# Transformer: linear attention, cross attention, six local-attention layers with gated feed-forward

A Trainium2 kernel in raw Bass, and a series of changes to it. Each change is traced through the code, then its result is given.

The kernel keeps 16 batches of a 128 by 128 activation in `x` and runs five engine programs that are ordered only by hand-written semaphores. A linear-attention phase and a cross-attention phase come first, then six layers of windowed attention in quarter steps, each followed by a feed-forward part over four groups of four batches. In the feed-forward part the tensor engine's `shifted` writes `bank[0]`, the vector and scalar engines fill the two halves of `lnz`, and `norm` feeds `front_T`, `take_T_ff`, `split`, `hidden` and `down`, after which `back` adds `bank[6]` to `x`. Weights such as `w2` have one buffer each, which the sync engine reloads for the next layer once a semaphore says that the current layer has used it. A last addition of the copy kept in `ybuf` and a last normalisation give the output.

## The inputs

The reference program's inputs, by name, type and shape:

~~~text
x: float32 [16, 128, 128]
ctx_2048: float32 [16, 77, 256]
L0_attn_gamma: float32 [128]
L0_attn_beta: float32 [128]
L0_attn_Wqkv: float32 [128, 384]
L0_attn_Wout: float32 [128, 128]
L0_xattn_Wq: float32 [128, 1024]
L0_xattn_Wkv: float32 [256, 2048]
L0_xattn_null_kv: float32 [2, 64]
L0_xattn_Wout: float32 [1024, 128]
L0_xattn_ln_scale: float32 [128]
L0_xattn_ln_bias: float32 [128]
L0_ffn_Wqkv: float32 [6, 128, 3072]
L0_ffn_q_scale: float32 [6, 64]
L0_ffn_k_scale: float32 [6, 64]
L0_ffn_Wo: float32 [6, 1024, 128]
L0_ffn_ln_g: float32 [6, 128]
L0_ffn_ln_b: float32 [6, 128]
L0_ffn_W1: float32 [6, 128, 682]
L0_ffn_b1: float32 [6, 682]
L0_ffn_W2: float32 [6, 341, 128]
L0_ffn_b2: float32 [6, 128]
~~~

## The kernel

This version passes the check below. Parts that the changes do not touch are left out, as marked.

~~~python
from contextlib import ExitStack
import numpy as np
import concourse.bass as bass
from concourse import mybir
F32 = mybir.dt.float32
F32R = mybir.dt.float32r
BF16 = mybir.dt.bfloat16
ALU = mybir.AluOpType
ACT = mybir.ActivationFunctionType
AX = mybir.AxisListType
P = 128
B = 16
D = 128
H = 16
DH = 64
INNER = H * DH
CTX = 256
CK = CTX // P
M = 77
NULLK = M + 1
HD = D // H
LAYERS = 6
FF = 341
FB = 3
WINDOW = 32
HQ = 4
QUARTERS = H // HQ
QW = HQ * DH
G = 4
GROUPS = B // G
PER = 2 * QUARTERS
OUTER = B // 2
STEPS = B * QUARTERS
CREDIT = 8
MASKED = -1e30
FBLK = [(j * P, min(P, FF - j * P)) for j in range(FB)]
class At:
    def __init__(self, i, k):
        self.s = i * PER + k
        self.batch = i * 2 + k // QUARTERS
        self.two = i + k // PER
        self.q = k % QUARTERS
        self.pair = k % 2
        self.bpair = (k // QUARTERS) % 2
def quarter_steps(eng, body, tail):
    for k in range(PER):
        body(0, k, lambda lag: k - lag >= 0)
    with eng.Fori(1, OUTER) as i:
        for k in range(PER):
            body(i, k, lambda lag: True)
    for k in range(tail):
        body(OUTER, k, lambda lag: k - lag < 0)
def build(nc, t, out):
    ctx = ExitStack()
    with ctx:
        def sb(name, shape, dt=F32):
            return ctx.enter_context(nc.sbuf_tensor(name, shape, dt))
        def sem(name):
            return ctx.enter_context(nc.semaphore(name))
# ... lines 60 to 139 left out
        bank = [ctx.enter_context(nc.psum_tensor(f"bank{i}", [P, 512], F32)) for i in range(8)]
        QKB, TB_, SB_, PTB, VB, OB = bank[0:2], bank[2], bank[3:5], bank[5], bank[6], bank[7]
# ... lines 142 to 184 left out
        def step_sem(name):
            step_sems[name] = sem(name)
            return step_sems[name]
# ... lines 188 to 204 left out
        den_done = step_sem("den_done")
        rden_done = step_sem("rden_done")
        pr_done = step_sem("pr_done")
        pT_ps = step_sem("pT_ps")
        pT_done = step_sem("pT_done")
        v_ps = step_sem("v_ps")
        v_done = step_sem("v_done")
        o_ps = step_sem("o_ps")
        oT_done = step_sem("oT_done")
        y_ps = step_sem("y_ps")
        y_done = step_sem("y_done")
        post2 = sem("post2")
        kept = sem("kept")
        last_z = sem("last_z")
        tab_cos = sem("tab_cos")
        tab_done = sem("tab_done")
        wq_hi = sem("wq_hi")
        wq_split = sem("wq_split")
        w1_hi = sem("w1_hi")
        w1_split = sem("w1_split")
        f_shift = sem("f_shift")
        f_z = sem("f_z")
        f_z0 = sem("f_z0")
        f_b2 = sem("f_b2")
        f_T = sem("f_T")
        f_xT = sem("f_xT")
        f_hi = sem("f_hi")
        f_split = sem("f_split")
# ... lines 233 to 235 left out
        f_y = sem("f_y")
        f_x = sem("f_x")
        block = ctx.enter_context(nc.Block())
        def start_with_credit(eng, names, local=()):
            for n in names:
                eng.sem_inc(step_sems[n], CREDIT)
            for n in local:
                eng.sem_inc(step_sems[n], CREDIT + STEPS)
        class Phase:
            def __init__(self, local, base, bbase):
                self.local = local
                self.keys = P if local else NULLK
                self.base = base
                self.bbase = bbase
            def n(self, at, back=0):
                return at.s + (self.base + (CREDIT + 1 - back))
            def nb(self, at, back=0):
                return at.batch + (self.bbase + (CREDIT + 1 - back))
        def phase2():
            p = Phase(False, 0, 0)
            p.xb = 0
            return p
        def phase3(l):
            p = Phase(True, l * STEPS + STEPS, l * B + B)
            p.xb = l * (B + 1) + (B + 1)
            return p
        @block.sync
        def _(sp):
            xv = t["x"].rearrange("b p d -> p b d")
            for g in range(GROUPS):
                sp.dma_start(x[:, g * G:(g + 1) * G, :], xv[:, g * G:(g + 1) * G, :]).then_inc(ld_x, 16)
            col = lambda a: a.rearrange("(p o) -> p o", o=1)
            row = lambda a: a.rearrange("(o p) -> o p", o=1)
# ... lines 269 to 280 left out
            for dst, src in first:
                sp.dma_start(dst, src).then_inc(ld_c, 16)
            for r in range(2):
                for h in range(HQ):
                    sp.dma_start(vs2[M:M + 1, r, h * DH:(h + 1) * DH],
                                 t["L0_xattn_null_kv"][1:2, :]).then_inc(ld_c, 16)
            assert N_LD_C == len(first) + 2 * HQ
            def load_wq(l):
                for j in range(3):
                    sp.dma_start(wst[:, :, j * QW:(j + 1) * QW],
                                 t["L0_ffn_Wqkv"][l, :, j * INNER:(j + 1) * INNER]
                                 .rearrange("p (q n) -> p q n", q=QUARTERS)).then_inc(ld_wq, 16)
            def load_w1(l):
                sp.dma_start(w1st[:, :], t["L0_ffn_W1"][l]).then_inc(ld_w1, 16)
            def load_wo(l):
                sp.dma_start(wo[:, :, :], t["L0_ffn_Wo"][l].rearrange("(j p) n -> p j n", p=P)).then_inc(ld_wo, 16)
            def load_w2(l):
                sp.dma_start(w2[:, 0:2, :], t["L0_ffn_W2"][l, 0:2 * P, :].rearrange("(j p) n -> p j n", p=P)
                             ).then_inc(ld_w2, 16)
                sp.dma_start(w2[0:FF - 2 * P, 2, :], t["L0_ffn_W2"][l, 2 * P:FF, :]).then_inc(ld_w2, 16)
            def load_ctx(b, slot):
                sp.dma_start(cst[:, slot, :], t["ctx_2048"][b]).then_inc(ld_ctx[slot], 16)
            for b in range(2):
                load_ctx(b, b)
# ... lines 305 to 311 left out
            for dst, src in tables:
                sp.dma_start(dst, src).then_inc(ld_tab, 16)
            assert N_LD_TAB == len(tables)
            load_w1(0)
            load_wo(0)
            load_w2(0)
            with sp.Fori(0, OUTER) as i:
                for b in range(2):
                    sp.wait_ge(c_ps, i * 2 + (b + 1))
                    load_ctx((i * 2 + (b + 2)) % B, b)
            with sp.Fori(0, LAYERS) as l:
                sp.wait_ge(wq_split, l + 1)
                load_wq((l + 1) % LAYERS)
                sp.wait_ge(w1_split, l + 1)
                load_w1((l + 1) % LAYERS)
                sp.wait_ge(y_done, l * B + (2 * B + CREDIT))
                load_wo((l + 1) % LAYERS)
                sp.wait_ge(f_x, l * GROUPS + GROUPS)
                load_w2((l + 1) % LAYERS)
            ov = out.rearrange("b p d -> p b d")
            for g in range(GROUPS):
                sp.wait_ge(ln_out, LN_FINAL + g + 1)
                sp.dma_start(ov[:, g * G:(g + 1) * G, :], x[:, g * G:(g + 1) * G, :]).then_inc(st_out, 16)
            for b in range(2):
                sp.wait_ge(ld_ctx[b], 16 * (OUTER + 1))
            sp.wait_ge(ld_wq, 16 * 3 * (LAYERS + 1))
            sp.wait_ge(ld_w1, 16 * (LAYERS + 1))
            sp.wait_ge(ld_wo, 16 * (LAYERS + 1))
            sp.wait_ge(ld_w2, 16 * 2 * (LAYERS + 1))
            sp.wait_ge(st_out, 16 * GROUPS)
        @block.gpsimd
        def _(pool):
# ... lines 344 to 361 left out
            def rsqrt_of(count):
                pool.wait_ge(ln_var, count)
                pool.tensor_tensor(lnrs[:, :], lnvar[:, :], half[:, :], ALU.pow).then_inc(ln_rs, 1)
            with pool.Fori(0, 2 * GROUPS) as n:
                rsqrt_of(n + 1)
            def normalise(ph, at):
                pool.wait_ge(rden_done, ph.n(at))
                w = pr[:, at.pair, :, 0:ph.keys]
                pool.tensor_tensor(w, w, rden[:, at.pair, :].unsqueeze(2).to_broadcast([P, HQ, ph.keys]),
                                   ALU.mult).then_inc(pr_done, 1)
            def body2(i, k, live):
                if live(2):
                    normalise(phase2(), At(i, k - 2))
            quarter_steps(pool, body2, 2)
            with pool.Fori(0, 2 * GROUPS) as n:
                rsqrt_of(n + (LN_POST2 + 1))
            def split_wq(l):
                pool.wait_ge(wq_hi, l + 1)
                pool.tensor_tensor(wl[:, :, :], wst[:, :, :], wh[:, :, :].bitcast(F32), ALU.subtract
                                   ).then_inc(wq_split, 1)
            split_wq(0)
            with pool.Fori(0, LAYERS) as l:
                ph = phase3(l)
                pool.wait_ge(w1_hi, l + 1)
                pool.tensor_tensor(w1l[:, :], w1st[:, :], w1h[:, :].bitcast(F32), ALU.subtract).then_inc(w1_split, 1)
                def add(at):
                    pool.wait_ge(rot_done, ph.n(at))
                    pool.tensor_tensor(ta[:, at.pair, :], ta[:, at.pair, :], tb[:, at.pair, :], ALU.add
                                       ).then_inc(add_done, 1)
                def scale(at):
                    pool.wait_ge(rn_done, ph.n(at))
                    pool.wait_ge(add_done, ph.n(at))
                    pool.wait_ge(t_ps, ph.n(at, 2))
                    pool.tensor_tensor(qks[:, at.pair, :].rearrange("p (h d) -> p h d", d=DH),
                                       ta[:, at.pair, :].rearrange("p (h d) -> p h d", d=DH),
                                       rn[:, at.pair, :].unsqueeze(2).to_broadcast([P, 2 * HQ, DH]),
                                       ALU.mult).then_inc(qks_done, 1)
                def body(i, k, live):
                    if live(0):
                        add(At(i, k))
                    if live(2):
                        normalise(ph, At(i, k - 2))
                    if live(0):
                        scale(At(i, k))
                quarter_steps(pool, body, 2)
                with pool.Fori(0, GROUPS) as g:
                    rsqrt_of(l * GROUPS + g + (LN_FF + 1))
                    pool.wait_ge(f_z, l * GROUPS + g + 1)
                    pool.wait_ge(f_z0, l * GROUPS + g + 1)
                    pool.tensor_tensor(x[:, bass.ds(g * G, G), :], x[:, bass.ds(g * G, G), :],
                                       b2[:, bass.ds(l, 1), :].to_broadcast([P, G, D]), ALU.add).then_inc(f_b2, 1)
                split_wq(l + 1)
            with pool.Fori(0, GROUPS) as n:
                rsqrt_of(n + (LN_FINAL + 1))
        @block.vector
        def _(dve):
            dve.memset(v1[:, :, D:D + 1], 1.0).then_inc(dve_const, 1)
            dve.memset(kz[:], 0.0).then_inc(dve_const, 1)
            dve.memset(kz2[:], 0.0).then_inc(dve_const, 1)
            dve.memset(x[:, B:B + 1, :], 0.0).then_inc(dve_const, 1)
            dve.memset(lnbias[:], float(np.log(2.0 ** 8))).then_inc(dve_const, 1)
            start_with_credit(dve, ["kz_done", "mx_done", "sub_done", "den_done", "rden_done", "y_done"],
                              ["rot_done", "ssq_raw", "ssq_done"])
            dve.wait_ge(ld_c, 16 * N_LD_C)
            dve.wait_ge(dve_const, 5)
            for h in range(2):
                dve.tensor_copy(kz2[h * DH:(h + 1) * DH, :, :, h, M:NULLK].rearrange("p a b o -> p (a b) o"),
                                nullk[h * DH:(h + 1) * DH, :].unsqueeze(1).to_broadcast([DH, 4, 1])
                                ).then_inc(dve_const, 1)
            def norm(count, src, dst, eps, n=None):
                for j in range(G):
                    ins = dve.bn_stats(lnstat[:, j, :], src(j))
                ins.then_inc(ln_stats, 1)
                dve.wait_ge(ln_stats, count)
                dve.tensor_copy(lnseen[:, :], lnstat[:, 0, 0:1])
                for j in range(G):
                    ins = dve.bn_aggr(lnmv[:, j, :], lnstat[:, j, :])
                ins.then_inc(ln_mv, 1)
                dve.wait_ge(ln_mv, count)
                dve.tensor_scalar(lnvar[:, :].unsqueeze(2), lnmv[:, :, 1:2], eps, None, ALU.add
                                  ).then_inc(ln_var, 1)
                dve.wait_ge(ln_rs, count)
                for j in range(G):
                    ins = dve.tensor_scalar(dst(j), src(j), lnmv[:, j, 0:1], lnrs[:, j:j + 1],
                                            ALU.subtract, ALU.mult)
                ins.then_inc(ln_out, 1)
            def xg(g):
                return lambda j: x[:, bass.ds(g * G + j, 1), :].rearrange("p o d -> p (o d)")
            zg = lambda j: lnz[:, j, :]
            ng = lambda j: lnx[:, j, :]
            dve.wait_ge(ld_x, 16 * GROUPS)
            with dve.Fori(0, GROUPS) as g:
                norm(g * 2 + 1, xg(g), ng, 1e-5)
                dve.wait_ge(g_qkv, g + 1)
                for j in range(G):
# ... lines 457 to 459 left out
                for j in range(G):
                    ins = dve.scalar_tensor_tensor(qk1[:, j, :], bank[1 + j][:, 0:2 * D], 0.0, neg[:, j, :],
                                                   ALU.max, ALU.add)
                ins.then_inc(g_qk1, 1)
                dve.wait_ge(g_kv, g + 1)
# ... lines 465 to 470 left out
                for j in range(G):
                    o = bank[5 + j // 2][:, (j % 2) * 160:(j % 2) * 160 + D + H]
                    ins = dve.tensor_scalar(den1[:, j, :], o[:, D:D + H], 1e-6, None, ALU.add)
                ins.then_inc(g_den, 1)
                dve.wait_ge(g_den, g + 1)
# ... lines 476 to 484 left out
                dve.scalar_tensor_tensor(lnz[:, :, :], x[:, bass.ds(g * G, G), :], 2.0,
                                         bank[7][:, :].rearrange("p (j d) -> p j d", d=D),
                                         ALU.mult, ALU.add).then_inc(g_z, 1)
                dve.wait_ge(g_z, g + 1)
                norm(g * 2 + 2, zg, xg(g), 1e-5)
# ... lines 490 to 513 left out
            def row_sum(ph, at):
                dve.wait_ge(exp_done, ph.n(at))
                dve.tensor_reduce(den[:, at.pair, :], pr[:, at.pair, :, 0:ph.keys], AX.X, ALU.add
                                  ).then_inc(den_done, 1)
                dve.wait_ge(den_done, ph.n(at))
                dve.wait_ge(pr_done, ph.n(at, 2))
                dve.reciprocal(rden[:, at.pair, :], den[:, at.pair, :]).then_inc(rden_done, 1)
            def residual2(ph, at):
                dve.wait_ge(y_ps, ph.nb(at))
                dve.tensor_copy(ybuf[:, bass.ds(at.batch, 1), :].rearrange("p o d -> p (o d)"), VB[:, 256:384]
                                ).then_inc(y_done, 1)
            def body2(i, k, live):
# ... lines 526 to 546 left out
            quarter_steps(dve, body2, 4)
            with dve.Fori(0, GROUPS) as g:
                norm(g * 2 + (LN_POST2 + 1), lambda j: ybuf[:, bass.ds(g * G + j, 1), :].rearrange("p o d -> p (o d)"),
                     ng, 1e-6)
                dve.wait_ge(ln_out, g * 2 + (LN_POST2 + 1))
                dve.tensor_tensor(lnx[:, :, :], lnx[:, :, :], lns2[:, :].unsqueeze(1).to_broadcast([P, G, D]),
                                  ALU.mult).then_inc(post2, 1)
                dve.wait_ge(post2, g * 3 + 1)
                dve.tensor_tensor(lnz[:, :, :], lnx[:, :, :], lnb2[:, :].unsqueeze(1).to_broadcast([P, G, D]),
                                  ALU.add).then_inc(post2, 1)
                dve.wait_ge(post2, g * 3 + 2)
                dve.tensor_tensor(lnz[:, :, :], lnz[:, :, :], x[:, bass.ds(g * G, G), :], ALU.add
                                  ).then_inc(post2, 1)
                dve.wait_ge(post2, g * 3 + 3)
                norm(g * 2 + (LN_POST2 + 2), zg, xg(g), 1e-5)
            dve.wait_ge(ld_tab, 16 * N_LD_TAB)
            with dve.Fori(0, LAYERS) as l:
                ph = phase3(l)
                dve.wait_ge(f_x, l * GROUPS)
                sc = qks_all[:, bass.ds(l, 1), :, :].rearrange("p o a d -> p (o a) d")
                dve.tensor_copy(vec[:, :].unsqueeze(1), vec_all[:, bass.ds(l, 1), :])
                dve.tensor_tensor(rot_tab[:, 0, :, :], rot_cs[:, 0, :, :], sc, ALU.mult)
                dve.tensor_tensor(rot_tab[:, 1, :, 0:32], rot_cs[:, 1, :, 0:32], sc[:, :, 32:64], ALU.mult)
                dve.tensor_tensor(rot_tab[:, 1, :, 32:64], rot_cs[:, 1, :, 32:64], sc[:, :, 0:32], ALU.mult
                                  ).then_inc(tab_done, 1)
                dve.wait_ge(tab_done, l + 1)
                def rotate(at):
                    dve.wait_ge(sq_done, ph.n(at))
                    dve.wait_ge(qks_done, ph.n(at, 2))
                    src = QKB[at.pair][:, :].rearrange("p (a h d) -> p a h d", a=2, d=DH)
                    cosp = ta[:, at.pair, :].rearrange("p (a h d) -> p a h d", a=2, d=DH)
# ... lines 578 to 585 left out
                def norms(at):
                    dve.wait_ge(sq_done, ph.n(at))
                    dve.tensor_reduce(ssq[:, at.pair, :], sq[:, at.pair, :].rearrange("p (h d) -> p h d", d=DH),
                                      AX.X, ALU.add).then_inc(ssq_raw, 1)
                    dve.wait_ge(ssq_raw, ph.n(at))
                    dve.tensor_scalar(ssq[:, at.pair, :], ssq[:, at.pair, :], 1e-24, None, ALU.max
                                      ).then_inc(ssq_done, 1)
                def residual(at):
                    dve.wait_ge(y_ps, ph.nb(at))
                    xb = x[:, bass.ds(at.batch, 1), :].rearrange("p o d -> p (o d)")
                    dve.tensor_tensor(xb, xb, VB[:, 256:384], ALU.add).then_inc(y_done, 1)
                def body(i, k, live):
                    if live(4) and At(i, k - 4).q == 3:
# ... lines 599 to 604 left out
                    if live(2):
                        row_sum(ph, At(i, k - 2))
                    if live(0) and k % QUARTERS == 3:
                        nxt = At(i, k + 1)
                        xT_split(ph, nxt, nxt.batch + (ph.xb + 1))
                xT_split(ph, At(0, 0), ph.xb + 1)
                quarter_steps(dve, body, 4)
                def front(g):
                    c = l * GROUPS + g + 1
                    dve.wait_ge(f_shift, c)
                    dve.tensor_copy(lnz[:, :, 64:128], bank[0][:, 0:G * 64].rearrange("p (j d) -> p j d", d=64)
                                    ).then_inc(f_z, 1)
                    dve.wait_ge(f_z, c)
                    dve.wait_ge(f_z0, c)
                    norm(l * GROUPS + g + (LN_FF + 1), zg, ng, 1e-5)
                def split(g):
                    c = l * GROUPS + g + 1
                    dve.wait_ge(f_xT, c)
                    dve.tensor_copy(xfTh[:, :, :], xfT[:, :, :]).then_inc(f_hi, 1)
                    dve.wait_ge(f_hi, c)
                    dve.tensor_tensor(xfTl[:, :, :], xfT[:, :, :], xfTh[:, :, :].bitcast(F32), ALU.subtract
                                      ).then_inc(f_split, 1)
                def back(g):
                    for j, (c0, cn) in enumerate(FBLK):
                        dve.wait_ge(f_gel, (l * GROUPS + g) * FB + (j + 1))
                        dve.scalar_tensor_tensor(hT[0:cn, j, :], bank[2 + 2 * (j % 2)][0:cn, :],
                                                 b1a[0:cn, j:j + 1], gel[0:cn, j % 2, :],
                                                 ALU.add, ALU.mult).then_inc(f_h, 1)
                    dve.wait_ge(f_y, l * GROUPS + g + 1)
                    dve.wait_ge(f_b2, l * GROUPS + g + 1)
                    xs = x[:, bass.ds(g * G, G), :]
                    dve.tensor_tensor(xs, xs, bank[6][:, :].rearrange("p (j d) -> p j d", d=D), ALU.add
                                      ).then_inc(f_x, 1)
                front(0)
                split(0)
                with dve.Fori(1, GROUPS) as g:
                    front(g)
                    back(g - 1)
                    split(g)
                back(GROUPS - 1)
            dve.wait_ge(kept, GROUPS)
            with dve.Fori(0, GROUPS) as g:
                xs = x[:, bass.ds(g * G, G), :]
                dve.wait_ge(ln_out, g + LN_FINAL)
                dve.tensor_tensor(lnz[:, :, :], xs, ybuf[:, bass.ds(g * G, G), :], ALU.add).then_inc(last_z, 1)
                dve.wait_ge(last_z, g + 1)
                norm(g + (LN_FINAL + 1), zg, xg(g), 1e-5)
        @block.scalar
        def _(act):
            start_with_credit(act, ["qT_done", "exp_done", "pT_done", "v_done", "oT_done"],
                              ["sq_done", "ln_done", "rn_done", "kT_done"])
            act.wait_ge(ld_c, 16 * N_LD_C)
            with act.Fori(0, GROUPS) as g:
                act.wait_ge(g_T, g + 1)
                act.activation(xnT[:, :, :], bank[0][:, :].rearrange("p (j t) -> p j t", t=P), ACT.Identity,
                               bias=bet[:, 0:1], scale=gam[:, 0:1]).then_inc(g_xnT, 1)
                act.wait_ge(g_min, g + 1)
                act.activation(neg[:, :, :], neg[:, :, :], ACT.Exp).then_inc(g_exp, 1)
                act.wait_ge(dve_const, 7)
                act.wait_ge(g_qk1, g + 1)
                for j in range(G):
                    ins = act.activation(v1[:, j, 0:D], bank[1 + j][:, 2 * D:3 * D], ACT.Copy)
                ins.then_inc(g_v1, 1)
                act.wait_ge(g_q1T_ps, g + 1)
                act.activation(q1T[:, :, :], bank[0][:, :].rearrange("p (j t) -> p j t", t=P), ACT.Copy
                               ).then_inc(g_q1T, 1)
                act.wait_ge(g_o1T_ps, g + 1)
                act.activation(o1T[:, :, :], bank[0][:, :].rearrange("p (j t) -> p j t", t=P), ACT.Copy
                               ).then_inc(g_o1T, 1)
            def take_x(ph, at, n):
                act.wait_ge(xT_ps, n - 2) if not isinstance(n, int) or n > 2 else None
                act.activation(xin[:, at.bpair, :], x[:, bass.ds(at.batch, 1), :].rearrange("p o d -> p (o d)"),
                               ACT.Copy).then_inc(x_in, 1)
            def exps(ph, at):
                act.wait_ge(sub_done, ph.n(at))
                w = pr[:, at.pair, :, 0:ph.keys]
                act.activation(w, w, ACT.Exp).then_inc(exp_done, 1)
            def take_pT(ph, at):
                act.wait_ge(pT_ps, ph.n(at))
                act.wait_ge(o_ps, ph.n(at, 2))
                act.activation(pT[0:ph.keys, at.pair, :, :],
                               PTB[0:ph.keys, :].rearrange("p (h t) -> p h t", t=P), ACT.Copy
                               ).then_inc(pT_done, 1)
            def take_v(ph, at):
                act.wait_ge(v_ps, ph.n(at))
                act.wait_ge(o_ps, ph.n(at, 2))
                if ph.local:
                    dst, rows = vs[:, at.pair, :], P
                else:
                    dst, rows = vs2[0:M, at.pair, :], M
                act.activation(dst, VB[0:rows, 0:QW], ACT.Copy).then_inc(v_done, 1)
            def take_o(ph, at):
                act.wait_ge(o_ps, ph.n(at))
                act.wait_ge(y_ps, ph.nb(at, 2))
                act.activation(oT[:, at.bpair, 2 * at.q:2 * at.q + 2, :],
                               OB[:, 0:2 * P].rearrange("p (j t) -> p j t", t=P), ACT.Copy
                               ).then_inc(oT_done, 1)
            def body2(i, k, live):
                ph = phase2()
                if live(0):
# ... lines 705 to 708 left out
                    act.activation(qT[:, at.pair, :, :],
                                   QKB[at.pair][:, 0:2 * P].rearrange("p (j t) -> p j t", t=P), ACT.Copy,
                                   scale=DH ** -0.5).then_inc(qT_done, 1)
                if live(0) and k % QUARTERS == 2:
# ... lines 713 to 715 left out
                    exps(ph, At(i, k - 2))
                if live(3):
                    take_pT(ph, At(i, k - 3))
                    take_v(ph, At(i, k - 3))
                    take_o(ph, At(i, k - 3))
            act.wait_ge(ln_out, LN_POST2)
            take_x(phase2(), At(0, 0), 1)
            quarter_steps(act, body2, 3)
            def split_wq(l, n):
                act.wait_ge(ld_wq, n)
                act.activation(wh[:, :, :], wst[:, :, :], ACT.Copy).then_inc(wq_hi, 1)
            split_wq(0, 16 * 3)
            with act.Fori(0, GROUPS) as g:
                act.wait_ge(ln_out, g * 2 + (LN_POST2 + 2))
                act.activation(ybuf[:, bass.ds(g * G, G), :], x[:, bass.ds(g * G, G), :], ACT.Copy).then_inc(kept, 1)
            with act.Fori(0, LAYERS) as l:
                ph = phase3(l)
                def squares(at):
                    act.wait_ge(qk_ps, ph.n(at))
                    act.wait_ge(ssq_done, ph.n(at, 2))
                    act.activation(sq[:, at.pair, :], QKB[at.pair][:, :], ACT.Square).then_inc(sq_done, 1)
                def inverse_norm(at):
                    act.wait_ge(ssq_done, ph.n(at))
                    act.activation(lnr[:, at.pair, :], ssq[:, at.pair, :], ACT.Ln, scale=2.0 ** 16
                                   ).then_inc(ln_done, 1)
                    act.wait_ge(ln_done, ph.n(at))
                    act.wait_ge(qks_done, ph.n(at, 2))
                    act.activation(rn[:, at.pair, :], lnr[:, at.pair, :], ACT.Exp, scale=-0.5,
                                   bias=lnbias[:, 0:1]).then_inc(rn_done, 1)
                def take_T(at):
                    act.wait_ge(t_ps, ph.n(at))
                    act.wait_ge(s_ps, ph.n(at, 2))
                    act.activation(qT[:, at.pair, :, :], TB_[:, 0:2 * P].rearrange("p (j t) -> p j t", t=P),
                                   ACT.Copy).then_inc(qT_done, 1)
                    for h in range(2):
                        r = slice(h * DH, (h + 1) * DH)
                        ins = act.activation(kz[r, at.pair, :, h, :],
                                             TB_[r, 2 * P:4 * P].rearrange("p (j t) -> p j t", t=P), ACT.Copy)
                    ins.then_inc(kT_done, 1)
                def body(i, k, live):
# ... lines 756 to 761 left out
                    if live(1):
                        take_T(At(i, k - 1))
                    if live(0):
                        inverse_norm(At(i, k))
                    if live(3):
                        take_v(ph, At(i, k - 3))
                        take_o(ph, At(i, k - 3))
                    if live(0) and k % QUARTERS == 2:
                        nxt = At(i, k + 2)
                        take_x(ph, nxt, nxt.batch + (ph.xb + 1))
                act.preload_act_table_set("natural_log_exp_and_others")
                act.wait_ge(ln_out, 4 * GROUPS)
                act.wait_ge(f_x, l * GROUPS)
                take_x(ph, At(0, 0), ph.xb + 1)
                act.wait_ge(ld_w1, l * 16 + 16)
                act.activation(w1h[:, :], w1st[:, :], ACT.Copy).then_inc(w1_hi, 1)
                quarter_steps(act, body, 3)
                def front(g):
                    act.activation(lnz[:, :, 0:64], x[:, bass.ds(g * G, G), 0:64], ACT.Copy).then_inc(f_z0, 1)
                def take_T_ff(g):
                    act.wait_ge(f_T, l * GROUPS + g + 1)
                    act.activation(xfT[:, :, :], bank[1][:, :].rearrange("p (j t) -> p j t", t=P), ACT.Identity,
                                   bias=vec[:, 1:2], scale=vec[:, 0:1]).then_inc(f_xT, 1)
                def back(g):
                    for j, (c0, cn) in enumerate(FBLK):
                        c = (l * GROUPS + g) * FB + (j + 1)
                        act.wait_ge(f_ab, c)
                        act.activation(gel[0:cn, j % 2, :], bank[3 + 2 * (j % 2)][0:cn, :], ACT.Gelu,
                                       bias=b1g[0:cn, j:j + 1]).then_inc(f_gel, 1)
# ... lines 791 to 794 left out
                take_T_ff(0)
                with act.Fori(1, GROUPS) as g:
                    act.wait_ge(ln_out, l * GROUPS + g + LN_FF)
                    front(g)
                    back(g - 1)
# ... lines 800 to 803 left out
        def _(pe):
# ... lines 805 to 807 left out
            pe.wait_ge(dve_const, 7)
            with pe.Fori(0, GROUPS) as g:
                pe.wait_ge(ln_out, g * 2 + 1)
                for j in range(G):
                    mm = pe.transpose(bank[0][:, j * P:(j + 1) * P], lnx[:, j, :], ident[:, :])
# ... lines 813 to 842 left out
            def transpose_x(ph, at, n):
                pe.wait_ge(x_in, n)
                ps = VB[:, 384:512]
                for h, (r, moving) in enumerate(((slice(0, 64), ident), (slice(64, 128), shift if ph.local else ident))):
                    mm = pe.matmul(ps[r, :], xin[:, at.bpair, r], moving[:, :], start=True, stop=True)
                mm.then_inc(xT_ps, 1)
            def sims(ph, at):
                pe.wait_ge(qT_done, ph.n(at))
                pe.wait_ge(kT_done if ph.local else kz_done, ph.n(at))
                pe.wait_ge(sub_done, ph.n(at, 2))
                ps, w = SB_[at.pair], 2 * ph.keys
                keys = kz if ph.local else kz2
                if ph.local:
                    pe.matmul(ps[:, :], ident_bf[:, :], mask_bf[:, :, :].rearrange("p h j -> p (h j)"),
                              start=True, stop=False)
                for j in range(2):
                    mm = pe.matmul(ps[:, j * w:(j + 1) * w], qT[:, at.pair, j, :],
                                   keys[:, at.pair, j, :, :].rearrange("p h j -> p (h j)"),
                                   start=not ph.local, stop=not ph.local or j == 1)
                mm.then_inc(s_ps, 1)
            def transpose_p(ph, at):
                pe.wait_ge(pr_done, ph.n(at))
                pe.wait_ge(pT_done, ph.n(at, 1))
                for h in range(HQ):
                    mm = pe.transpose(PTB[0:ph.keys, h * P:(h + 1) * P], pr[:, at.pair, h, 0:ph.keys], ident[:, :])
                mm.then_inc(pT_ps, 1)
            def weighted_v(ph, at):
                pe.wait_ge(pT_done, ph.n(at))
                pe.wait_ge(v_done, ph.n(at))
                pe.wait_ge(oT_done, ph.n(at, 1))
                val = vs if ph.local else vs2
                for h in range(HQ):
                    r = slice((h % 2) * DH, (h % 2 + 1) * DH)
                    mm = pe.matmul(OB[r, (h // 2) * P:(h // 2 + 1) * P], val[:, at.pair, h * DH:(h + 1) * DH],
                                   pT[0:ph.keys, at.pair, h, :], start=True, stop=True)
                mm.then_inc(o_ps, 1)
            def project_o(ph, at):
                pe.wait_ge(oT_done, ph.n(at))
                w = wo if ph.local else wout2
                for j in range(INNER // P):
                    mm = pe.matmul(VB[:, 256:384], oT[:, at.bpair, j, :], w[:, j, :],
                                   start=(j == 0), stop=(j == INNER // P - 1))
                mm.then_inc(y_ps, 1)
            def context_T(at, n):
                pe.wait_ge(ld_ctx[at.bpair], at.two * 16 + 16)
                pe.wait_ge(xT_done, n - 1) if not isinstance(n, int) or n > 1 else None
                for c in range(CK):
                    mm = pe.transpose(TB_[:, c * M:(c + 1) * M], cst[:, at.bpair, c * P:(c + 1) * P], ident[0:M, 0:M])
                mm.then_inc(c_ps, 1)
# ... lines 892 to 904 left out
            def values2(ph, at):
                pe.wait_ge(v_done, ph.n(at, 1))
                for ck in range(CK):
                    mm = pe.matmul(VB[0:M, 0:QW], ctxT[:, at.bpair, ck, :],
                                   wkv2[:, ck, INNER + at.q * QW:INNER + (at.q + 1) * QW],
                                   start=(ck == 0), stop=(ck == CK - 1))
                mm.then_inc(v_ps, 1)
            def free_vb(ph, at):
                if at.q == 0:
                    pe.wait_ge(y_done, ph.nb(at, 1))
# ... lines 915 to 946 left out
            with pe.Fori(0, LAYERS) as l:
                ph = phase3(l)
                def three(ps, xh, xl, whi, wlo, last=True):
                    pe.matmul(ps, xh, whi, start=True, stop=False)
                    pe.matmul(ps, xh, wlo, start=False, stop=False)
                    return pe.matmul(ps, xl, whi, start=False, stop=True)
                def project_qk(at):
                    pe.wait_ge(sq_done, ph.n(at, 2))
                    pe.wait_ge(rot_done, ph.n(at, 2))
                    three(QKB[at.pair][:, :], xTh[:, at.bpair, :], xTl[:, at.bpair, :],
                          wh[:, at.q, 0:2 * QW], wl[:, at.q, 0:2 * QW]).then_inc(qk_ps, 1)
                def project_v(at):
                    pe.wait_ge(v_done, ph.n(at, 1))
                    three(VB[:, 0:QW], xTh[:, at.bpair, :], xTl[:, at.bpair, :],
                          wh[:, at.q, 2 * QW:3 * QW], wl[:, at.q, 2 * QW:3 * QW]).then_inc(v_ps, 1)
                def transpose_qk(at):
                    pe.wait_ge(qks_done, ph.n(at))
                    pe.wait_ge(qT_done, ph.n(at, 1))
                    pe.wait_ge(kT_done, ph.n(at, 1))
                    for j in range(4):
                        mm = pe.transpose(TB_[:, j * P:(j + 1) * P], qks[:, at.pair, j * P:(j + 1) * P], ident[:, :])
                    mm.then_inc(t_ps, 1)
# ... lines 969 to 984 left out
                        transpose_x(ph, nxt, nxt.batch + (ph.xb + 1))
                    if live(1):
                        transpose_qk(At(i, k - 1))
                    if live(3):
                        at = At(i, k - 3)
                        free_vb(ph, at)
                        if live(0) and k % QUARTERS == 3:
                            pe.wait_ge(xT_done, At(i, k + 1).batch + (ph.xb + 1))
                        project_v(at)
                        weighted_v(ph, at)
                    if live(1):
                        sims(ph, At(i, k - 1))
                pe.wait_ge(f_x, l * GROUPS)
                pe.wait_ge(wq_split, l + 1)
                pe.wait_ge(ld_wo, l * 16 + 16)
                transpose_x(ph, At(0, 0), ph.xb + 1)
                quarter_steps(pe, body, 4)
                def shifted(g):
                    pe.wait_ge(f_z, l * GROUPS + g)
                    pe.matmul(bank[0][:, 0:G * 64].rearrange("p (j d) -> p j d", d=64), shift[:, :],
                              x[:, bass.ds(g * G, G), 64:128], start=True, stop=True).then_inc(f_shift, 1)
                def front_T(g):
                    pe.wait_ge(ln_out, l * GROUPS + g + (LN_FF + 1))
                    pe.wait_ge(f_xT, l * GROUPS + g)
                    for j in range(G):
                        mm = pe.transpose(bank[1][:, j * P:(j + 1) * P], lnx[:, j, :], ident[:, :])
                    mm.then_inc(f_T, 1)
                def hidden(g):
                    pe.wait_ge(f_split, l * GROUPS + g + 1)
                    for j, (c0, cn) in enumerate(FBLK):
                        if j == 2:
                            pe.wait_ge(f_h, (l * GROUPS + g) * FB + 1)
                        for a in range(2):
                            c = a * FF + c0
                            mm = three(bank[2 + 2 * (j % 2) + a][0:cn, :], w1h[:, c:c + cn], w1l[:, c:c + cn],
                                       xfTh[:, :, :].rearrange("p j t -> p (j t)"),
                                       xfTl[:, :, :].rearrange("p j t -> p (j t)"))
                        mm.then_inc(f_ab, 1)
                def down(g):
                    pe.wait_ge(f_h, (l * GROUPS + g) * FB + FB)
                    for b in range(G):
                        for j, (c0, cn) in enumerate(FBLK):
                            mm = pe.matmul(bank[6][:, b * P:(b + 1) * P], hT[0:cn, j, b * P:(b + 1) * P],
                                           w2[0:cn, j, :], start=(j == 0), stop=(j == FB - 1))
                    mm.then_inc(f_y, 1)
                pe.wait_ge(y_done, l * B + (2 * B + CREDIT))
                pe.wait_ge(w1_split, l + 1)
                pe.wait_ge(ld_w2, l * 32 + 32)
                shifted(0)
                front_T(0)
                with pe.Fori(1, GROUPS) as g:
                    shifted(g)
                    hidden(g - 1)
                    front_T(g)
                    pe.wait_ge(f_x, l * GROUPS + g - 1)
                    down(g - 1)
                hidden(GROUPS - 1)
                pe.wait_ge(f_x, l * GROUPS + GROUPS - 1)
                down(GROUPS - 1)
N_LD_C = 13 + 2 * HQ
N_LD_TAB = 4
NVEC = 2 + 2 * FB
LN_POST2 = 2 * GROUPS
LN_FF = 4 * GROUPS
LN_FINAL = LN_FF + LAYERS * GROUPS
INPUTS = ["x", "ctx_2048", "L0_attn_gamma", "L0_attn_beta", "L0_attn_Wqkv", "L0_attn_Wout", "L0_xattn_Wq",
          "L0_xattn_Wkv", "L0_xattn_null_kv", "L0_xattn_Wout", "L0_xattn_ln_scale", "L0_xattn_ln_bias",
          "L0_ffn_Wqkv", "L0_ffn_Wo", "L0_ffn_W1", "L0_ffn_W2", "L0_ffn_b2"]
def laid_out(inputs):
    scales = np.stack([inputs["L0_ffn_q_scale"], inputs["L0_ffn_k_scale"]], 1).reshape(LAYERS, 2 * DH)
    b1 = np.zeros((LAYERS, 2, FB * P), inputs["L0_ffn_b1"].dtype)
    b1[:, :, :FF] = np.asarray(inputs["L0_ffn_b1"]).reshape(LAYERS, 2, FF)
    rows = [np.asarray(inputs["L0_ffn_ln_g"])[:, None], np.asarray(inputs["L0_ffn_ln_b"])[:, None],
            b1.reshape(LAYERS, 2 * FB, P)]
    named = {"qk_scales": scales, "vectors": np.concatenate(rows, 1).transpose(2, 0, 1)}
    return {name: np.ascontiguousarray(a) for name, a in named.items()}
# ... lines 1061 to 1081 left out
def kernel(**inputs):
    import concourse.bacc as bacc
    from concourse.bass_utils import run_bass_kernel_spmd
    nc = bacc.Bacc("TRN2", target_bir_lowering=False, num_devices=1)
# ... lines 1086 to 1088 left out
    for name, a in arrays.items():
        feeds[f"in_{name}"] = a
        t[name] = nc.dram_tensor(f"in_{name}", a.shape, mybir.dt.from_np(a.dtype), kind="ExternalInput").ap()
    out = nc.dram_tensor("out_y", (B, P, D), F32, kind="ExternalOutput").ap()
# ... lines 1093 to 1096 left out
~~~

## The check

Each version is built for the chip and then run in the instruction-level simulator with its race detector on. The run must end, and the outputs must be finite and agree with the reference within bounds. A version can fail by a data race (a PSUM bank conflict among them), a semaphore race, a deadlock, NaN or inf, wrong values, a read of memory that it has not written, or a refusal by the build. The simulator fills memory that was never written with NaN and refuses most reads of bytes that still belong to an earlier tile.

## Change 1, to the kernel above

~~~diff
--- before.py
+++ after.py
@@ -326,7 +326,7 @@
                 load_w1((l + 1) % LAYERS)
                 sp.wait_ge(y_done, l * B + (2 * B + CREDIT))
                 load_wo((l + 1) % LAYERS)
-                sp.wait_ge(f_x, l * GROUPS + GROUPS)
+                sp.wait_ge(f_x, l * GROUPS + (GROUPS + 1))
                 load_w2((l + 1) % LAYERS)
             ov = out.rearrange("b p d -> p b d")
             for g in range(GROUPS):
@@ -406,7 +406,7 @@
                 quarter_steps(pool, body, 2)
                 with pool.Fori(0, GROUPS) as g:
                     rsqrt_of(l * GROUPS + g + (LN_FF + 1))
-                    pool.wait_ge(f_z, l * GROUPS + g + 1)
+                    pool.wait_ge(f_z, l * GROUPS + g + 2)
                     pool.wait_ge(f_z0, l * GROUPS + g + 1)
                     pool.tensor_tensor(x[:, bass.ds(g * G, G), :], x[:, bass.ds(g * G, G), :],
                                        b2[:, bass.ds(l, 1), :].to_broadcast([P, G, D]), ALU.add).then_inc(f_b2, 1)
@@ -422,6 +422,8 @@
             dve.memset(lnbias[:], float(np.log(2.0 ** 8))).then_inc(dve_const, 1)
             start_with_credit(dve, ["kz_done", "mx_done", "sub_done", "den_done", "rden_done", "y_done"],
                               ["rot_done", "ssq_raw", "ssq_done"])
+            dve.sem_inc(f_z, 1)
+            dve.sem_inc(f_x, 1)
             dve.wait_ge(ld_c, 16 * N_LD_C)
             dve.wait_ge(dve_const, 5)
             for h in range(2):
@@ -562,7 +564,7 @@
             dve.wait_ge(ld_tab, 16 * N_LD_TAB)
             with dve.Fori(0, LAYERS) as l:
                 ph = phase3(l)
-                dve.wait_ge(f_x, l * GROUPS)
+                dve.wait_ge(f_x, l * GROUPS + 1)
                 sc = qks_all[:, bass.ds(l, 1), :, :].rearrange("p o a d -> p (o a) d")
                 dve.tensor_copy(vec[:, :].unsqueeze(1), vec_all[:, bass.ds(l, 1), :])
                 dve.tensor_tensor(rot_tab[:, 0, :, :], rot_cs[:, 0, :, :], sc, ALU.mult)
@@ -614,12 +616,12 @@
                     dve.wait_ge(f_shift, c)
                     dve.tensor_copy(lnz[:, :, 64:128], bank[0][:, 0:G * 64].rearrange("p (j d) -> p j d", d=64)
                                     ).then_inc(f_z, 1)
-                    dve.wait_ge(f_z, c)
+                    dve.wait_ge(f_z, c + 1)
                     dve.wait_ge(f_z0, c)
                     norm(l * GROUPS + g + (LN_FF + 1), zg, ng, 1e-5)
                 def split(g):
                     c = l * GROUPS + g + 1
-                    dve.wait_ge(f_xT, c)
+                    dve.wait_ge(f_xT, c + 1)
                     dve.tensor_copy(xfTh[:, :, :], xfT[:, :, :]).then_inc(f_hi, 1)
                     dve.wait_ge(f_hi, c)
                     dve.tensor_tensor(xfTl[:, :, :], xfT[:, :, :], xfTh[:, :, :].bitcast(F32), ALU.subtract
@@ -653,6 +655,7 @@
         def _(act):
             start_with_credit(act, ["qT_done", "exp_done", "pT_done", "v_done", "oT_done"],
                               ["sq_done", "ln_done", "rn_done", "kT_done"])
+            act.sem_inc(f_xT, 1)
             act.wait_ge(ld_c, 16 * N_LD_C)
             with act.Fori(0, GROUPS) as g:
                 act.wait_ge(g_T, g + 1)
@@ -771,7 +774,7 @@
                         take_x(ph, nxt, nxt.batch + (ph.xb + 1))
                 act.preload_act_table_set("natural_log_exp_and_others")
                 act.wait_ge(ln_out, 4 * GROUPS)
-                act.wait_ge(f_x, l * GROUPS)
+                act.wait_ge(f_x, l * GROUPS + 1)
                 take_x(ph, At(0, 0), ph.xb + 1)
                 act.wait_ge(ld_w1, l * 16 + 16)
                 act.activation(w1h[:, :], w1st[:, :], ACT.Copy).then_inc(w1_hi, 1)
@@ -994,18 +997,18 @@
                         weighted_v(ph, at)
                     if live(1):
                         sims(ph, At(i, k - 1))
-                pe.wait_ge(f_x, l * GROUPS)
+                pe.wait_ge(f_x, l * GROUPS + 1)
                 pe.wait_ge(wq_split, l + 1)
                 pe.wait_ge(ld_wo, l * 16 + 16)
                 transpose_x(ph, At(0, 0), ph.xb + 1)
                 quarter_steps(pe, body, 4)
                 def shifted(g):
-                    pe.wait_ge(f_z, l * GROUPS + g)
+                    pe.wait_ge(f_z, l * GROUPS + g + 1)
                     pe.matmul(bank[0][:, 0:G * 64].rearrange("p (j d) -> p j d", d=64), shift[:, :],
                               x[:, bass.ds(g * G, G), 64:128], start=True, stop=True).then_inc(f_shift, 1)
                 def front_T(g):
                     pe.wait_ge(ln_out, l * GROUPS + g + (LN_FF + 1))
-                    pe.wait_ge(f_xT, l * GROUPS + g)
+                    pe.wait_ge(f_xT, l * GROUPS + g + 1)
                     for j in range(G):
                         mm = pe.transpose(bank[1][:, j * P:(j + 1) * P], lnx[:, j, :], ident[:, :])
                     mm.then_inc(f_T, 1)
@@ -1036,10 +1039,10 @@
                     shifted(g)
                     hidden(g - 1)
                     front_T(g)
-                    pe.wait_ge(f_x, l * GROUPS + g - 1)
+                    pe.wait_ge(f_x, l * GROUPS + g)
                     down(g - 1)
                 hidden(GROUPS - 1)
-                pe.wait_ge(f_x, l * GROUPS + GROUPS - 1)
+                pe.wait_ge(f_x, l * GROUPS + GROUPS)
                 down(GROUPS - 1)
 N_LD_C = 13 + 2 * HQ
 N_LD_TAB = 4
~~~

The change gives `f_z`, `f_x` and `f_xT` one increment at the start and raises waits on them by one. Two things are to be checked: whether every wait on these three semaphores stands exactly one above its old count, and whether each starting increment comes from the engine that later increments that semaphore, ahead of its first counted use.

The printed waits on `f_z` are the GPSIMD engine's before `b2`, the vector engine's in `front` and the tensor engine's in `shifted`. `f_x` is awaited by the sync engine, by three engines at the top of a layer and twice before `down`; `f_xT` is awaited in `split` and in `front_T`. That is 3 + 6 + 2 = 11 waits. The diff raises each by one, as in `c` to `c + 1` and `g - 1` to `g`, so each still asks for the same number of real operations behind the starting increment.

`front` and `back` on the vector engine increment `f_z` and `f_x`; `take_T_ff` on the scalar engine increments `f_xT`. `dve.sem_inc(f_z, 1)` and `dve.sem_inc(f_x, 1)` stand ahead of that engine's first wait, on `ld_c`, and `act.sem_inc(f_xT, 1)` stands likewise, so nothing can hold them back.

Each semaphore ends at 1 + 6 * 4 = 25. The highest waits, 20 + 5 on the sync engine, 20 + 3 + 2 on GPSIMD and 24 + 1 in `split`, ask for 25, so every wait is met.

Verdict: it passes the check.

Result: the version passed the check.

## Change 2, on top of change 1

~~~diff
--- before.py
+++ after.py
@@ -621,7 +621,7 @@
                     norm(l * GROUPS + g + (LN_FF + 1), zg, ng, 1e-5)
                 def split(g):
                     c = l * GROUPS + g + 1
-                    dve.wait_ge(f_xT, c + 1)
+                    dve.wait_ge(f_xT, c)
                     dve.tensor_copy(xfTh[:, :, :], xfT[:, :, :]).then_inc(f_hi, 1)
                     dve.wait_ge(f_hi, c)
                     dve.tensor_tensor(xfTl[:, :, :], xfT[:, :, :], xfTh[:, :, :].bitcast(F32), ALU.subtract
~~~

The change lowers by one the count of `f_xT` for which `split` waits on the vector engine. Two things are to be checked: whether `take_T_ff` has written the same group's `xfT` before `split` copies it into `xfTh`, and whether `take_T_ff` of the next group cannot overwrite `xfT` before `split` has read it.

In the version it starts from, `act.sem_inc(f_xT, 1)` gives `f_xT` one increment at the start, and the activation in `take_T_ff` adds one per group as it fills `xfT`. In layer 0, group 0, `c` is 0 * 4 + 0 + 1 = 1, so `dve.wait_ge(f_xT, c)` is met by the starting increment alone.

Before `xfT` holds this group, the last `tensor_scalar` of `norm` must raise `ln_out`, `front_T` must make four transposes into `bank[1]`, and the scalar engine must run its activation. On the vector engine `split(0)` comes right behind that same `tensor_scalar`, and its wait ahead of the copy is already met. The copy into `xfTh` therefore runs ahead of the transposes and the activation and reads `xfT` before its first write. Later groups could read the previous group's data.

For the overwrite, `hidden(g)` waits for `f_split` ahead of `front_T(g + 1)` in the tensor engine's stream, and `f_split` comes from the subtraction that is `split`'s last read. That place holds; the first read is the fault.

Verdict: it reads memory that it has not written, or goes out of bounds.

Result: the version read memory that it had not written, or went out of bounds.

~~~text
RuntimeError: Attempt to read data for sbuf tensor xfT (id: 80) accessed memory that's uninitialized
~~~

## Change 3, on top of change 1

~~~diff
--- before.py
+++ after.py
@@ -616,7 +616,7 @@
                     dve.wait_ge(f_shift, c)
                     dve.tensor_copy(lnz[:, :, 64:128], bank[0][:, 0:G * 64].rearrange("p (j d) -> p j d", d=64)
                                     ).then_inc(f_z, 1)
-                    dve.wait_ge(f_z, c + 1)
+                    dve.wait_ge(f_z, c)
                     dve.wait_ge(f_z0, c)
                     norm(l * GROUPS + g + (LN_FF + 1), zg, ng, 1e-5)
                 def split(g):
~~~

The change lowers by one the count of `f_z` for which the vector engine's `front` waits before `norm`. Two things are to be checked: whether columns 0:64 of `lnz` are written by the scalar engine before `norm` reads them, and whether the copy into columns 64:128 of `lnz` has completed before `bn_stats` reads them.

Columns 0:64 of `lnz` are written by the scalar engine's `front`, which raises `f_z0` once per group. `f_z0` received no starting increment, and `dve.wait_ge(f_z0, c)` asks for `l * GROUPS + g + 1`, which counts this very group. That half is complete before `norm` begins.

Columns 64:128 are written by the vector engine's own `tensor_copy` from `bank[0]`, which raises `f_z`. In the version it starts from, `dve.sem_inc(f_z, 1)` has already made `f_z` 1. In layer 0, group 0, `c` is 1, so `dve.wait_ge(f_z, c)` passes without the copy's increment; in each later group it counts the copies only up to the group before.

The first `bn_stats` of `norm` then reads `lnz[:, j, :]`, all 128 columns, behind a copy that nothing has shown to be complete. The Trainium skill's VectorE page states that the pipeline flush does not make a same-engine read-after-write safe and that a semaphore does. Here no semaphore covers the copy, so the write and the read of `lnz` race.

Verdict: it fails with a data race.

Result: the version failed with a data race.

~~~text
RaceCondition: Single-core race (core 0)
READ(lnz) without proper synchronization with prior op WRITE(lnz) which is DVE instruction #1412, but this READ is only synchronized with DVE instructions through #1411.
Prior Instruction I-1662 : DVE TensorCopy wait:S[f_shift]>=R[DVE_tmp_1149] out=[dt.float32@lnz_set+64:[[512, 128], [128, 4], [1, 64]]] in=[dt.float32@bank0_set:[[512, 128], [1, 256]]]  update:S[f_z]++1
Current Instruction I-1665 : DVE BNStats wait:S[f_z0]>=R[DVE_tmp_1149] out=[dt.float32@lnstat_set:[[24, 128], [1, 6]]] in=[dt.float32@lnz_set:[[512, 128], [1, 128]]] 
~~~

## Change 4, on top of change 1

~~~diff
--- before.py
+++ after.py
@@ -326,7 +326,7 @@
                 load_w1((l + 1) % LAYERS)
                 sp.wait_ge(y_done, l * B + (2 * B + CREDIT))
                 load_wo((l + 1) % LAYERS)
-                sp.wait_ge(f_x, l * GROUPS + (GROUPS + 1))
+                sp.wait_ge(f_x, l * GROUPS + GROUPS)
                 load_w2((l + 1) % LAYERS)
             ov = out.rearrange("b p d -> p b d")
             for g in range(GROUPS):
~~~

The change lowers by one the count of `f_x` for which the sync engine waits before `load_w2`. Two things are to be checked: whether `down` of the layer's last group has finished reading `w2` before the load overwrites it, and whether the `ld_w2` count for which the tensor engine waits still denotes the weights of its own layer.

`w2` is a single buffer, and `down` reads it in every group. With the starting increment, `f_x` stands at `l * GROUPS + 1` plus the number of groups that `back` has finished in the layer. `sp.wait_ge(f_x, l * GROUPS + GROUPS)` thus passes after three of the four: in layer 0 at 4 = 1 + 3, when `back(2)` completes.

The vector engine's last loop trip is `front(3)`, `back(2)`, `split(3)`. So `load_w2` is released before `split(3)`, while `hidden(3)` still waits for `f_split` and `down(GROUPS - 1)` for all three `f_h` products of group 3. The sync engine's earlier waits in the trip, on `wq_split`, `w1_split` and `y_done`, were met before the feed-forward groups began. The DMA writes the next layer's weights into `w2` with nothing between it and the twelve matmuls of the last `down`, which is a data race on `w2`.

`pe.wait_ge(ld_w2, l * 32 + 32)` counts two DMAs per layer and is passed before group 0. It shows that the layer's own weights arrived, but as a lower bound it cannot hold off a later load.

Verdict: it fails with a data race.

Result: the version failed with a data race.

~~~text
RaceCondition: Single-core race (core 0)
READ(w2) without proper synchronization with prior op WRITE(w2) that updates ld_w2 to 48, but this READ only waited on ld_w2 >= 32. The prior op is SDMA packets on HWDGE queue of SP (qSPDynamicHW) engines 0,1,2,3,4,5,6,7,8,9,10,11,12,13,14,15 (#59 on engine 0).
Prior Instruction I-171 :  SP DMACopy out=[dt.float32@w2_set:[[384, 128], [128, 2], [1, 128]], R64[SP_bcreg0_lo:SP_bcreg0_hi]] in=[dt.float32@in_L0_ffn_W2_set:R[SP_tmp_169][[128, 128], [16384, 2], [1, 128]], R64[SP_bcreg0_lo:SP_bcreg0_hi]] queue=qSPDynamicHW mode=Copy oob_is_err=True cce_op=AluOpType.bypass single_packet=False ant_dge_precooked=True  update:S[ld_w2]+=16
[cut]
~~~

## Change 5, on top of change 1

~~~diff
--- before.py
+++ after.py
@@ -1008,7 +1008,7 @@
                               x[:, bass.ds(g * G, G), 64:128], start=True, stop=True).then_inc(f_shift, 1)
                 def front_T(g):
                     pe.wait_ge(ln_out, l * GROUPS + g + (LN_FF + 1))
-                    pe.wait_ge(f_xT, l * GROUPS + g + 1)
+                    pe.wait_ge(f_xT, l * GROUPS + g)
                     for j in range(G):
                         mm = pe.transpose(bank[1][:, j * P:(j + 1) * P], lnx[:, j, :], ident[:, :])
                     mm.then_inc(f_T, 1)
@@ -1039,10 +1039,10 @@
                     shifted(g)
                     hidden(g - 1)
                     front_T(g)
-                    pe.wait_ge(f_x, l * GROUPS + g)
+                    pe.wait_ge(f_x, l * GROUPS + g - 1)
                     down(g - 1)
                 hidden(GROUPS - 1)
-                pe.wait_ge(f_x, l * GROUPS + GROUPS)
+                pe.wait_ge(f_x, l * GROUPS + GROUPS - 1)
                 down(GROUPS - 1)
 N_LD_C = 13 + 2 * HQ
 N_LD_TAB = 4
~~~

The change lowers by one the tensor engine's waits on `f_xT` in `front_T` and on `f_x` before each `down`. Two things are to be checked: whether `take_T_ff` has read the previous group from `bank[1]` before `front_T` writes it, and whether `back` has read the previous group from `bank[6]` before `down` writes it.

`front_T(g)` writes `bank[1]`, which `take_T_ff` read for group g - 1. In the tensor engine's stream `hidden(g - 1)` stands ahead of it and waits for `f_split` at `l * GROUPS + g`. That increment is made by `split(g - 1)`, which first passed `dve.wait_ge(f_xT, c + 1)`: the starting increment plus `take_T_ff` of group g - 1. The read of `bank[1]` is therefore over. For group 0 of a later layer, `hidden(GROUPS - 1)` of the layer before gives the same chain; in layer 0 there is no earlier `take_T_ff`.

`down(g - 1)` writes `bank[6]`, which `back(g - 2)` read. It still waits for `f_h` at `(l * GROUPS + g - 1) * FB + FB`, all three products of `back(g - 1)`. The vector engine runs `back(g - 2)`, `split(g - 1)`, `front(g)`, `back(g - 1)`, and the Trainium skill's PSUM page calls its queue strict FIFO, so the addition that reads `bank[6]` lies ahead of those products. `down(3)` waits for the products of `back(3)`, which follow `back(2)`. `down(0)` of a later layer stands behind `pe.wait_ge(f_x, l * GROUPS + 1)`, which counts all earlier backs.

Verdict: it passes the check.

Result: the version passed the check.

## Change 6, on top of change 1

~~~diff
--- before.py
+++ after.py
@@ -1003,7 +1003,7 @@
                 transpose_x(ph, At(0, 0), ph.xb + 1)
                 quarter_steps(pe, body, 4)
                 def shifted(g):
-                    pe.wait_ge(f_z, l * GROUPS + g + 1)
+                    pe.wait_ge(f_z, l * GROUPS + g)
                     pe.matmul(bank[0][:, 0:G * 64].rearrange("p (j d) -> p j d", d=64), shift[:, :],
                               x[:, bass.ds(g * G, G), 64:128], start=True, stop=True).then_inc(f_shift, 1)
                 def front_T(g):
~~~

The change lowers by one the count of `f_z` for which `shifted` waits on the tensor engine. Two things are to be checked: whether the vector engine's `front` has copied the previous group out of `bank[0]` before `shifted` writes it, and whether the group of `x` that `shifted` reads holds its final attention residual and not yet `b2`.

`shifted(g)` writes `bank[0]`, and the vector engine's `front(g - 1)` copies the previous group out of it. In the tensor engine's stream `front_T(g - 1)` stands ahead of `shifted(g)`: for g = 1 it is the `front_T(0)` before the loop, for g = 2 and 3 the one in the trip before. It waits for `ln_out` at `l * GROUPS + (g - 1) + (LN_FF + 1)`, the end of that group's `norm`. That `norm` began only after `dve.wait_ge(f_z, c + 1)`, the starting increment plus the copy of group g - 1. So the copy is over. For group 0 of a later layer, `front_T(3)` of the layer before gives this order; in layer 0 there is no earlier `front` copy.

The residual adds are counted by `pe.wait_ge(y_done, l * B + (2 * B + CREDIT))` ahead of `shifted(0)`: credit 8, 16 from cross attention and 16 for each of l + 1 layers, which is 16l + 40. `b2` is added after `pool.wait_ge(f_z, l * GROUPS + g + 2)`, which includes the copy of group g, and that copy waits for `f_shift` from `shifted(g)`. The group of `x` read is the right one.

Verdict: it passes the check.

Result: the version passed the check.

## Change 7, on top of change 1

~~~diff
--- before.py
+++ after.py
@@ -406,7 +406,7 @@
                 quarter_steps(pool, body, 2)
                 with pool.Fori(0, GROUPS) as g:
                     rsqrt_of(l * GROUPS + g + (LN_FF + 1))
-                    pool.wait_ge(f_z, l * GROUPS + g + 2)
+                    pool.wait_ge(f_z, l * GROUPS + g + 1)
                     pool.wait_ge(f_z0, l * GROUPS + g + 1)
                     pool.tensor_tensor(x[:, bass.ds(g * G, G), :], x[:, bass.ds(g * G, G), :],
                                        b2[:, bass.ds(l, 1), :].to_broadcast([P, G, D]), ALU.add).then_inc(f_b2, 1)
~~~

The change lowers by one the count of `f_z` for which the GPSIMD engine waits before adding `b2` to `x`. Two things are to be checked: whether the scalar engine's `front` has read columns 0:64 of that group of `x` before the addition, and whether `shifted` has read columns 64:128 of it before the addition.

The scalar engine's `front` reads columns 0:64 of the group and raises `f_z0`, which has no starting increment. `pool.wait_ge(f_z0, l * GROUPS + g + 1)` is unchanged and counts exactly this group, so that read is over before the addition.

With the starting increment in `f_z`, the lowered wait counts the copies only up to group g - 1 and says nothing of `shifted(g)`. But ahead of it in the same loop trip stands `rsqrt_of(l * GROUPS + g + (LN_FF + 1))`, whose first line is `pool.wait_ge(ln_var, count)`. Each `norm` raises `ln_var` once, and this count is the one that the vector engine's `front(g)` passes to `norm`.

In `front(g)` that `norm` comes after `dve.wait_ge(f_z, c + 1)`, which is the starting increment plus the copy of group g. The copy itself waited for `f_shift` at `c`, which the matmul of `shifted(g)` raises on completion. So `ln_var` reaching the count implies that columns 64:128 have been read, and the addition of `b2` comes after both reads.

Verdict: it passes the check.

Result: the version passed the check.

## Change 8, on top of change 1

~~~diff
--- before.py
+++ after.py
@@ -997,7 +997,7 @@
                         weighted_v(ph, at)
                     if live(1):
                         sims(ph, At(i, k - 1))
-                pe.wait_ge(f_x, l * GROUPS + 1)
+                pe.wait_ge(f_x, l * GROUPS)
                 pe.wait_ge(wq_split, l + 1)
                 pe.wait_ge(ld_wo, l * 16 + 16)
                 transpose_x(ph, At(0, 0), ph.xb + 1)
~~~

The change lowers by one the count of `f_x` for which the tensor engine waits before a layer's first `transpose_x`. Two things are to be checked: whether `back` of the previous layer's last group has read `bank[6]` before `transpose_x` writes `VB`, and whether `xin` holds a batch copied by `take_x` from the finished `x`.

`VB` is `bank[6]`, which `back` of the previous layer's last group reads whole, and `transpose_x` writes columns 384:512 of it. The lowered wait counts the starting increment and 4l - 1 backs, one too few for that group. `transpose_x` itself begins with `pe.wait_ge(x_in, n)`, where n is `ph.xb + 1`. The scalar engine raises `x_in` to that number in `take_x(ph, At(0, 0), ph.xb + 1)`; a layer makes 1 + 16 = 17 such copies, the step `B + 1` in `ph.xb`.

That `take_x` stands behind `act.wait_ge(f_x, l * GROUPS + 1)`: the starting increment plus all 4l backs. So `back(GROUPS - 1)` has read `bank[6]` before `x_in` reaches n, and only then do the matmuls write `VB`. In layer 0 there is no earlier `back`.

For `xin`, the same scalar wait means that every group of `x` has received the last addition of the layer before, and `act.wait_ge(ln_out, 4 * GROUPS)` covers the 16 norms of the two earlier phases for layer 0. The activation that raises `x_in` is the copy into `xin`, so the tensor engine reads a finished batch.

Verdict: it passes the check.

Result: the version passed the check.
